# Early Exp activation in the scalar engine's image-prompt norm step

A Trainium2 kernel in raw Bass, reviewed for correctness before it was run.

## The reference

~~~python
import numpy as np
import jax
import jax.numpy as jnp
def _softmax(x, axis=-1):
    return jax.nn.softmax(x, axis=axis)
def _gelu(x):
    return jax.nn.gelu(x, approximate=True)
def _silu(x):
    return jax.nn.silu(x)
def _sigmoid(x):
    return jax.nn.sigmoid(x)
def _layernorm(x, axis=-1, eps=1e-05):
    m = jnp.mean(x, axis=axis, keepdims=True)
    v = jnp.var(x, axis=axis, keepdims=True)
    return (x - m) / jnp.sqrt(v + eps)
def _scatter_add(tgt, idx, src, axis=0):
    return tgt.at[idx].add(src)
def _segment_sum(src, seg, n):
    return jax.ops.segment_sum(src, seg, n)
kernel_name = 'mk_xattn_seq_d2_seqx_r4_21ef65'
def setup_inputs(seed: int=0):
    np.random.seed(seed)
    _w = jnp.asarray
    def _rec_inputs():
        import jax
        import jax.numpy as jnp
        _rk = jax.random.key(seed)
        x = -0.000719 + 1.001 * jax.random.normal(jax.random.fold_in(_rk, 1), (4, 512, 320), jnp.float32)
        _lenS = 512 - jax.random.randint(jax.random.fold_in(_rk, 7), (4,), 0, max(1, 512 // 4) + 1, jnp.int32)
        _lenS2 = 1024 - jax.random.randint(jax.random.fold_in(_rk, 8), (4,), 0, max(1, 1024 // 4) + 1, jnp.int32)
        _ctx_2048P = jax.random.normal(jax.random.fold_in(_rk, 11), (4, 16, 512), jnp.float32)
        _ctx_2048c = jax.random.dirichlet(jax.random.fold_in(_rk, 511), 0.3 * jnp.ones((16,), jnp.float32), (4, 1024))
        _ctx_2048t = jnp.einsum('bsk,bkd->bsd', _ctx_2048c, _ctx_2048P)
        _ctx_2048t = _ctx_2048t * jax.lax.rsqrt(jnp.mean(jnp.square(_ctx_2048t)) + 1e-12) * 0.953939
        ctx_2048 = 0.00257118 + 0.99863 * (_ctx_2048t + 0.3 * jax.random.normal(jax.random.fold_in(_rk, 611), (4, 1024, 512), jnp.float32))
        fside_S_0 = jax.random.uniform(jax.random.fold_in(_rk, 12), (512,), jnp.float32, 0.0, 0.999706)
        return (x, ctx_2048, fside_S_0)
    x, ctx_2048, fside_S_0 = _rec_inputs()
    def _L0_xattn_setup():
        import jax, jax.numpy as jnp
        import numpy as np
        HEADS = 20
        NUM_TOKENS = 4
        IP_SCALE = 1.0
        SEM_SCALE = 0.5
        RESCALE = 1.0
        EPS = 1e-12
        def _l2norm(x, axis=-1):
            n = jnp.sqrt(jnp.sum(x * x, axis=axis, keepdims=True))
            return x / jnp.maximum(n, EPS)
        key = jax.random.key(seed)
        ks = jax.random.split(key, 10)
        B, S, C = (2, 256, 320)
        T, E = (81, 512)
        inp = {'hidden_states': jax.random.normal(ks[0], (B, S, C), jnp.float32), 'encoder_hidden_states': jax.random.normal(ks[1], (B, T, E), jnp.float32), 'spatial_mask': jax.random.uniform(ks[2], (S,), jnp.float32), 'W_q': jax.random.normal(ks[3], (C, C), jnp.float32) * C ** (-0.5), 'W_k': jax.random.normal(ks[4], (E, C), jnp.float32) * E ** (-0.5), 'W_v': jax.random.normal(ks[5], (E, C), jnp.float32) * E ** (-0.5), 'W_k_ip': jax.random.normal(ks[6], (E, C), jnp.float32) * E ** (-0.5), 'W_v_ip': jax.random.normal(ks[7], (E, C), jnp.float32) * E ** (-0.5), 'W_out': jax.random.normal(ks[8], (C, C), jnp.float32) * C ** (-0.5), 'b_out': jnp.zeros((C,), jnp.float32)}
        return inp
    _L0_xattn_all = _L0_xattn_setup()
    _L0_xattn_in = {k: v for k, v in _L0_xattn_all.items() if k in ('W_q', 'W_k', 'W_v', 'W_k_ip', 'W_v_ip', 'W_out', 'b_out')}
    del _L0_xattn_all
    def _L1_xattn_setup():
        import jax, jax.numpy as jnp
        import numpy as np
        NUM_HEADS = 20
        TEXT_LEN = 77
        IP_SCALE = 1.0
        def _attend(q, k, v, sm_scale):
            scores = jnp.einsum('bhsd,bhld->bhsl', q, k) * sm_scale
            probs = jax.nn.softmax(scores, axis=-1)
            return jnp.einsum('bhsl,bhld->bhsd', probs, v)
        def _split_heads(x, h):
            b, s, c = x.shape
            return x.reshape(b, s, h, c // h).transpose(0, 2, 1, 3)
        def _merge_heads(x):
            b, h, s, d = x.shape
            return x.transpose(0, 2, 1, 3).reshape(b, s, h * d)
        key = jax.random.key(seed)
        ks = jax.random.split(key, 8)
        B, S, C, CC, L = (8, 1024, 320, 512, TEXT_LEN + 4)
        sd_q = 1.0 / np.sqrt(C)
        sd_kv = 1.0 / np.sqrt(CC)
        return {'hidden_states': jax.random.normal(ks[0], (B, S, C), jnp.float32), 'encoder_hidden_states': jax.random.normal(ks[1], (B, L, CC), jnp.float32), 'Wq': jax.random.normal(ks[2], (C, C), jnp.float32) * sd_q, 'Wk': jax.random.normal(ks[3], (C, CC), jnp.float32) * sd_kv, 'Wv': jax.random.normal(ks[4], (C, CC), jnp.float32) * sd_kv, 'Wk_ip': jax.random.normal(ks[5], (C, CC), jnp.float32) * sd_kv, 'Wv_ip': jax.random.normal(ks[6], (C, CC), jnp.float32) * sd_kv, 'Wo': jax.random.normal(ks[7], (C, C), jnp.float32) * sd_q, 'bo': jnp.zeros((C,), jnp.float32)}
    _L1_xattn_all = _L1_xattn_setup()
    _L1_xattn_in = {k: v for k, v in _L1_xattn_all.items() if k in ('Wq', 'Wk', 'Wv', 'Wk_ip', 'Wv_ip', 'Wo', 'bo')}
    del _L1_xattn_all
    return {'x': x, 'ctx_2048': ctx_2048, 'fside_S_0': fside_S_0, 'L0_xattn_W_q': _L0_xattn_in['W_q'], 'L0_xattn_W_k': _L0_xattn_in['W_k'], 'L0_xattn_W_v': _L0_xattn_in['W_v'], 'L0_xattn_W_k_ip': _L0_xattn_in['W_k_ip'], 'L0_xattn_W_v_ip': _L0_xattn_in['W_v_ip'], 'L0_xattn_W_out': _L0_xattn_in['W_out'], 'L0_xattn_b_out': _L0_xattn_in['b_out'], 'L1_xattn_Wq': _L1_xattn_in['Wq'], 'L1_xattn_Wk': _L1_xattn_in['Wk'], 'L1_xattn_Wv': _L1_xattn_in['Wv'], 'L1_xattn_Wk_ip': _L1_xattn_in['Wk_ip'], 'L1_xattn_Wv_ip': _L1_xattn_in['Wv_ip'], 'L1_xattn_Wo': _L1_xattn_in['Wo'], 'L1_xattn_bo': _L1_xattn_in['bo']}
def reference(x, ctx_2048, fside_S_0, L0_xattn_W_q, L0_xattn_W_k, L0_xattn_W_v, L0_xattn_W_k_ip, L0_xattn_W_v_ip, L0_xattn_W_out, L0_xattn_b_out, L1_xattn_Wq, L1_xattn_Wk, L1_xattn_Wv, L1_xattn_Wk_ip, L1_xattn_Wv_ip, L1_xattn_Wo, L1_xattn_bo):
    import jax
    import jax.numpy as jnp
    def _L0_xattn_ref(hidden_states, encoder_hidden_states, spatial_mask, W_q, W_k, W_v, W_k_ip, W_v_ip, W_out, b_out):
        import jax, jax.numpy as jnp
        import numpy as np
        HEADS = 20
        NUM_TOKENS = 4
        IP_SCALE = 1.0
        SEM_SCALE = 0.5
        RESCALE = 1.0
        EPS = 1e-12
        def _l2norm(x, axis=-1):
            n = jnp.sqrt(jnp.sum(x * x, axis=axis, keepdims=True))
            return x / jnp.maximum(n, EPS)
        B, S, C = hidden_states.shape
        H = HEADS
        Dh = C // H
        attn_scale = Dh ** (-0.5)
        residual = hidden_states
        text_ehs = encoder_hidden_states[:, :-NUM_TOKENS]
        ip_ehs = encoder_hidden_states[:, -NUM_TOKENS:]
        def heads(x):
            return x.reshape(B, -1, H, Dh).transpose(0, 2, 1, 3)
        q = heads(hidden_states @ W_q)
        k_t = heads(text_ehs @ W_k)
        v_t = heads(text_ehs @ W_v)
        scores_t = jnp.einsum('bhsd,bhtd->bhst', q, k_t) * attn_scale
        probs_t = jax.nn.softmax(scores_t, axis=-1)
        text_out = jnp.einsum('bhst,bhtd->bhsd', probs_t, v_t)
        text_out = text_out.transpose(0, 2, 1, 3).reshape(B, S, C)
        k_ip = heads(ip_ehs @ W_k_ip)
        v_ip = heads(ip_ehs @ W_v_ip)
        attn_scores = jnp.einsum('bhsd,bhnd->bhsn', q, k_ip) * attn_scale
        qsem = jnp.einsum('bhst,bte->bhse', probs_t, text_ehs)
        qsem = _l2norm(qsem)
        ip_n = _l2norm(ip_ehs)
        sem = jnp.einsum('bhse,bne->bhsn', qsem, ip_n)
        sem = jax.lax.stop_gradient(sem)
        fused = attn_scores + SEM_SCALE * sem
        probs_ip = jax.nn.softmax(fused, axis=-1)
        probs_ip = probs_ip * spatial_mask[None, None, :, None]
        ip_out = jnp.einsum('bhsn,bhnd->bhsd', probs_ip, v_ip)
        ip_out = ip_out.transpose(0, 2, 1, 3).reshape(B, S, C)
        out = text_out + IP_SCALE * ip_out
        out = out @ W_out + b_out
        out = out + residual
        return out / RESCALE
    def _L1_xattn_ref(hidden_states, encoder_hidden_states, Wq, Wk, Wv, Wk_ip, Wv_ip, Wo, bo):
        import jax, jax.numpy as jnp
        import numpy as np
        NUM_HEADS = 20
        TEXT_LEN = 77
        IP_SCALE = 1.0
        def _attend(q, k, v, sm_scale):
            scores = jnp.einsum('bhsd,bhld->bhsl', q, k) * sm_scale
            probs = jax.nn.softmax(scores, axis=-1)
            return jnp.einsum('bhsl,bhld->bhsd', probs, v)
        def _split_heads(x, h):
            b, s, c = x.shape
            return x.reshape(b, s, h, c // h).transpose(0, 2, 1, 3)
        def _merge_heads(x):
            b, h, s, d = x.shape
            return x.transpose(0, 2, 1, 3).reshape(b, s, h * d)
        residual = hidden_states
        B, S, C = hidden_states.shape
        H = NUM_HEADS
        D = C // H
        sm_scale = 1.0 / jnp.sqrt(jnp.asarray(D, hidden_states.dtype))
        text = encoder_hidden_states[:, :TEXT_LEN, :]
        ip = encoder_hidden_states[:, TEXT_LEN:, :]
        q = _split_heads(hidden_states @ Wq.T, H)
        k = _split_heads(text @ Wk.T, H)
        v = _split_heads(text @ Wv.T, H)
        out_text = _merge_heads(_attend(q, k, v, sm_scale))
        k_ip = _split_heads(ip @ Wk_ip.T, H)
        v_ip = _split_heads(ip @ Wv_ip.T, H)
        out_ip = _merge_heads(_attend(q, k_ip, v_ip, sm_scale))
        out = out_text + IP_SCALE * out_ip
        out = out @ Wo.T + bo
        return out + residual
    x = _L0_xattn_ref(x, ctx_2048, fside_S_0, L0_xattn_W_q, L0_xattn_W_k, L0_xattn_W_v, L0_xattn_W_k_ip, L0_xattn_W_v_ip, L0_xattn_W_out, L0_xattn_b_out)
    x = _L1_xattn_ref(x, ctx_2048, L1_xattn_Wq, L1_xattn_Wk, L1_xattn_Wv, L1_xattn_Wk_ip, L1_xattn_Wv_ip, L1_xattn_Wo, L1_xattn_bo)
    return x
_drawn_inputs = setup_inputs
def setup_inputs(seed=0):
    import zlib
    import numpy as np
    out = dict(_drawn_inputs(seed))
    spreads = {'L0_xattn_b_out': (0.0, 0.1), 'L1_xattn_bo': (0.0, 0.1)}
    factors = {}
    for name, (base, spread) in spreads.items():
        noise = np.random.default_rng([zlib.crc32(name.encode()), seed]).standard_normal(out[name].shape)
        drawn = base * np.exp(spread * noise) if base else spread * noise
        out[name] = jnp.asarray(drawn.astype(out[name].dtype))
    for name, factor in factors.items():
        out[name] = (out[name] * factor).astype(out[name].dtype)
    return out
~~~

## The kernel before

This version produced NaN or inf:

~~~text
NonfiniteError: dt.float32@ip_n_set:[[8, 128], [1, 1]]_acted has 128 nonfinite elements, 100%
~~~

Parts that the change does not touch are left out, as marked.

~~~python
import math
from collections import Counter, deque
from contextlib import ExitStack
import concourse.bass as bass
from concourse import mybir
ALU = mybir.AluOpType
ACT = mybir.ActivationFunctionType
F32 = mybir.dt.float32
F32R = mybir.dt.float32r
BF16 = mybir.dt.bfloat16
AX_X = mybir.AxisListType.X
P = 128
HEADS = 20
GROUP = 2
RING = 5
EPS = 1e-12
LOWEST = -3.0e38
SEM_SCALE = 0.5
LAG_UNITS = 124
WINDOW = 4
PRODUCTS = 6
IP, TEXT1 = 4, 77
KEY_EDGE = (IP, TEXT1)
Q_RUNS = ((0, 3, 0), (3, 5, 1), (5, 6, 2))
K_RUNS = ((0, 3), (3, 5), (5, 6))
VH = 22
VCOLS = 2 * VH
SEG = 256
V_SLOTS = 2
V1 = 33
CTX_COL = 17
SUM_COL = (16, 32)
P_SLOTS = 4
E_SLOTS = 3
SPACING = 2
BACKLOG = 5
MAX_SPAN = {"lead": (8, 4), "woven": (12, 9), "tail": (8, 14)}
ROWS_BEHIND = {"lead": 1, "woven": 3, "tail": 6}
BATCHES, PARTS = 4, 2
B, SQ, D, E, T = BATCHES * PARTS, 512 // PARTS, 320, 512, 1024
DH = D // HEADS
SCALE = float(DH) ** -0.5
NM = -(-D // P)
NE = E // P
NT = T // P
ST = SQ // P
HS = HEADS * ST
NG = HEADS // GROUP
MW = [min(P, D - P * m) for m in range(NM)]
UNITS = [(layer, b) for layer in range(2) for b in range(B)]
UNIT_KEYS = 2
NU = NT // UNIT_KEYS
LAST = 2 * B - 1
BLOCKS = [(P * m // DH, (P * m + MW[m]) // DH) for m in range(NM)]
PER_GROUP = GROUP * NU
LAST_LOWS = PER_GROUP
# ... lines 57 to 651 left out
def cross_attention_pair(nc, a, out):
# ... lines 653 to 683 left out
    with ctx:
        def sb(name, shape, dt=F32):
            return ctx.enter_context(nc.sbuf_tensor(name, shape, dt))
        def psum(name):
            return ctx.enter_context(nc.psum_tensor(name, [P, 512], F32))
        def sem(name):
            return ctx.enter_context(nc.semaphore(name))
        def scratch(name, shape, dt):
            return nc.dram_tensor(name, shape, dt, kind="Internal").ap()
# ... lines 693 to 725 left out
        MR = GROUP * ST
# ... lines 727 to 743 left out
        one_of = sb("one_of", [P, 4])
        exp_table = sb("exp_table", [P, 1])
        val_raw = sb("val_raw", [P, 4, VCOLS])
        ip_sq = sb("ip_sq", [P, NE, IP])
        ip_n = sb("ip_n", [P, 2, IP])
        ip_rep = sb("ip_rep", [P, NE, HEADS, IP])
        v_block = sb("v_block", [HEADS * IP, 2, D])
# ... lines 751 to 753 left out
        FUSED, TURNED = HS * IP, NM * SQ
# ... lines 755 to 757 left out
        acc_all = ctx.enter_context(nc.psum_tensor("acc", [P, 4, 512], F32))
# ... lines 759 to 895 left out
        COMBINED = (4, 8)
        LOW_SPLITS = {"wq_split_lo": "wq_split", "x_split_lo": "x_split", "wo_split_lo": "wo_split"}
        SPLITS = {"wq_split": ("wq", w_q_raw, w_q, wq_nth), "x_split": ("x", x_raw, x_in, x_nth), "wo_split": ("wo", w_o_raw, w_o, wo_nth)}
        LOADED = {"wq": s_wq, "x": s_x, "wo": s_wo}
# ... lines 900 to 1054 left out
                elif kind == "k":
                    _, u, m, half, k = s
                    layer, w, t0 = UNITS[u][0], MW[m], 512 * half
                    key = ("k", u, m, half)
                    lo, hi = columns_of(key)
                    if k == 0:
                        if m == 0:
                            e.wait_ge(s_ctx[half], 16 * (kv_unit_nth[u] + 1))
                        if m == 0 and half == 0:
                            e.wait_ge(s_wk[layer], 16 * wk_nth[layer, u])
                        bank_free(*key)
                    mm = e.matmul(bank[bank_of[key]][0:w, lo:hi], (w_ip if layer else w_text)[:, k, P * m:P * m + w], ctx_t[:, k, t0 + lo:t0 + hi],
                                  start=(k == 0), stop=(k == NE - 1))
                    if k == NE - 1:
                        mm.then_inc(s_bg, 1)
                elif kind == "edge":
                    _, u, m, k = s
                    layer, w = UNITS[u][0], MW[m]
                    key = ("edge", u, m)
                    lo, hi = columns_of(key)
                    if k == 0:
                        e.wait_ge(s_edge, 16 * (B // PARTS) * (edge_nth[u] + 1))
                        e.wait_ge(s_wk[1 - layer], 16 * wk_nth[1 - layer, u])
                        bank_free(*key)
                    mm = e.matmul(bank[bank_of[key]][0:w, lo:hi], (w_text if layer else w_ip)[:, k, P * m:P * m + w], edge_ctx[layer][:, k, :],
                                  start=(k == 0), stop=(k == NE - 1))
                    if k == NE - 1:
                        mm.then_inc(s_bg, 1)
                elif kind == "ip_norm":
                    u = s[1]
                    e.wait_ge(s_ipsq, ip_nth[u] + 1)
                    e.wait_ge(s_mem, 3)
                    bg = bank_free(*s)
                    for k in range(NE):
                        mm = e.matmul(bg[:, 0:IP], ones[:], ip_sq[:, k, :], start=(k == 0), stop=(k == NE - 1))
                    mm.then_inc(s_bg, 1)
                elif kind == "ip_values":
                    u = s[1]
                    e.wait_ge(s_iprep, ip_nth[u] + 1)
                    e.wait_ge(s_wv, 32 * (v_unit_nth[u] + 1))
                    bg = bank_free(*s)
                    for k in range(NE):
                        mm = e.matmul(bg[0:HEADS * IP, 0:D], ip_rep[:, k, :, :].rearrange("p h n -> p (h n)"),
                                      v_weights(u)[1][:, k, :], start=(k == 0), stop=(k == NE - 1))
                    mm.then_inc(s_bg, 1)
                elif kind == "v":
                    _, u, blk, k = s
                    layer = UNITS[u][0]
                    text = layer == 0 or blk == NT
                    c = 0 if blk == NT else blk
                    w = P
                    cols = D + IP if layer == 0 else D
                    key = ("v", u, blk)
                    if k == 0:
                        if blk == 0:
                            e.wait_ge(s_wv, 32 * (v_unit_nth[u] + 1))
                            if layer == 0:
                                e.wait_ge(s_ipsc, 3 * ip_nth[u] + 3)
                        bank_free(*key)
                    wt = v_weights(u)[0 if text else 1]
                    mm = e.matmul(bank[bank_of[key]][0:w, 0:cols], ctx_t[:, k, c * P:c * P + w], wt[:, k, 0:cols],
                                  start=(k == 0), stop=(k == NE - 1))
                    if k == NE - 1:
                        mm.then_inc(s_bg, 1)
                elif kind == "turn_head":
                    _, u, h = s
                    w, side = 2 * V1, h % 2
                    e.wait_ge(s_out, rows_out[("l1_rows", head_end[u, h])])
                    bg = bank_free(*s)
                    for st in range(ST):
                        mm = e.transpose(bg[:, st * P:st * P + w], out_rows[0:w, side, st * P:(st + 1) * P], ident[0:w, 0:w])
                    mm.then_inc(s_bg, 1)
                elif kind == "probs_rows":
                    u = s[1]
                    e.wait_ge(s_fp, 4 * close0[u] + 4)
                    bg = bank_free(*s)
                    for st in range(ST):
                        mm = e.transpose(bg[0:HEADS * IP, st * P:(st + 1) * P], fused[:, st * HEADS * IP:(st + 1) * HEADS * IP], ident[:])
                    mm.then_inc(s_bg, 1)
                elif kind == "turn":
                    _, u, m, k = s
                    layer, b = UNITS[u]
                    w = MW[m]
                    key = ("turn", u, m)
                    if k == 0:
                        e.wait_ge(s_comb, comb_base[u] + (5 * (m + 1) if u == LAST else COMBINED[layer]))
                        if layer == 0:
                            e.wait_ge(*out_of_psum[job["probs_rows", u]])
                        bank_free(*key)
                    bg = bank[bank_of[key]]
                    fl = [attn[:, st, :, :].rearrange("p h d -> p (h d)")[:, P * m:P * m + w] for st in range(ST)]
                    if layer == 1:
                        for st in range(ST):
                            mm = e.transpose(bg[0:w, st * P:(st + 1) * P], fl[st], ident[:])
                        mm.then_inc(s_bg, 1)
                    elif k == 0:
                        e.matmul(bg[0:w, 0:SQ], v_block[:, batch_of(u) % 2, P * m:P * m + w], probs_t, start=True, stop=True)
                    else:
                        st = k - 1
                        mm = e.matmul(bg[0:w, st * P:(st + 1) * P], fl[st], ident[:], start=False, stop=True, skip_group_check=True)
                        if st == ST - 1:
                            mm.then_inc(s_bg, 1)
                elif kind == "finish":
                    _, u, m, k = s
                    layer, w, key = UNITS[u][0], MW[m], ("finish", u, m)
                    if u == LAST and m == 0:
                        e.wait_ge(*out_of_psum[job["turn", u, k]])
                    if k == 0:
                        if u < LAST:
                            e.wait_ge(*out_of_psum[job["turn", u, NM - 1]])
                        e.wait_ge(s_lo["wo"], 2 * wo_nth[u] + 2)
                        bank_free(*key)
                    for i, (wj, oj) in enumerate(((0, 0), (1, 0), (0, 1))):
                        mm = e.matmul(bank[bank_of[key]][0:w, 0:SQ], w_o[wj][0:MW[k], k, P * m:P * m + w], o_t[oj][0:MW[k], k, :],
                                      start=k == 0 and i == 0, stop=k == NM - 1 and i == 2)
                    if k == NM - 1:
                        mm.then_inc(s_bg, 1)
                if kind == "mix" and s[2] == 1 and s[3] == 1 and chunks[s[1]][3] == NU - 1:
                    heads_passed += 1
        @block.scalar
        def _(e):
            sq_count = 0
            for s in o.steps:
                kind = s[0]
                if kind == "score":
                    n = s[1]
                    ps, es = n % P_SLOTS, n % E_SLOTS
                    bank_s = score[n]
                    e.wait_ge(s_score, n + 1)
                    if n >= E_SLOTS:
                        m = n - E_SLOTS
                        e.wait_ge(s_low[on_pool[m]], low_nth[m])
                    e.activation(prob[:, es, :], bank_s[:, :], ACT.Exp, scale=SCALE)
                    if n >= P_SLOTS:
                        e.wait_ge(s_main, n - P_SLOTS + 1)
                    e.activation(prob_hi[:, ps, :], bank_s[:, :], ACT.Exp, scale=SCALE).then_inc(s_exp, 1)
                elif kind == "mix":
                    n, s2, k = s[1:]
                    g, u, h, r = chunks[n]
                    if r == NU - 1 and k == 1:
                        t0 = VCOLS * (1 - h % GROUP)
                        if s2 == 0:
                            e.wait_ge(s_acc, sq_count // 2 + 1)
                        else:
                            e.wait_ge(s_main, n + 1)
                        at = 0 if h % GROUP == 0 else SEG
                        if sq_count >= 4:
                            e.wait_ge(s_values, sq_count - 3)
                        e.activation(val_raw[:, sq_count % 4, :], acc[2 * s2 + v_turn[g] % 2][:, at:at + VCOLS], ACT.Copy).then_inc(s_copied, 1)
                        if sq_count:
                            e.wait_ge(s_sq, sq_count)
                        e.activation(squares.rearrange("p (x y) -> p x y", x=2),
                                     acc_all[:, 2 * s2:2 * s2 + 2, t0:t0 + SEG], ACT.Square,
                                     accum_out=sum_sq[:, u % 2, s2, h:h + 1]).then_inc(s_sq, 1)
                        sq_count += 1
                elif kind in SPLITS:
                    name, raw, (hi, lo), nth_of = SPLITS[kind]
                    u = s[1]
                    if name == "x" and UNITS[u][0] == 1:
                        raw = x_res
                        e.wait_ge(*out_of_psum[job["finish", u - B, NM - 1]])
                    else:
                        e.wait_ge(LOADED[name], 16 * NM * ((unit_nth if name == "x" else nth_of)[u] + 1))
                    if note[s] >= 0:
                        e.wait_ge(s_bg, note[s] + 1)
                    for h, f in zip(rows_of_chunks(hi), rows_of_chunks(raw)):
                        e.activation(h, f, ACT.Copy).then_inc(s_hi[name], 1)
                elif kind == "max_rows":
                    g = s[1]
                    layer, slot = UNITS[seq[g][0]][0], ring_of(g)
                    rows = slice(96, 96 + 3 * (layer + 1))
                    e.wait_ge(s_bg, job[s] + 1)
                    e.activation(q_ring[rows, slot, :, :].rearrange("p j t -> p (j t)"), bank[bank_of[s]][rows, :], ACT.Copy).then_inc(s_rows, 1)
                elif kind == "tokens":
                    _, b, c = s
                    e.wait_ge(s_tok[c % 2], 16 * (NT // 2 * b + c // 2 + 1))
                    if b:
                        e.wait_ge(s_main, tok_last[b - 1, c] + 1)
                    e.activation(tok_v[:, c, :, VCOLS:VCOLS + SEG], tok_stage[:, c % 2, :].rearrange("p (x y) -> p x y", x=2),
                                 ACT.Copy).then_inc(s_tokhi, 1)
                elif kind == "v_first":
                    i = v_nth["v", 0, s[1]]
                    e.wait_ge(s_v1, i + 1)
                    e.wait_ge(s_v2, i + 1)
                    e.wait_ge(s_v3, i + 1)
                    for j in range(GROUP):
                        at = j * (VCOLS + SEG)
                        e.activation(tok_v[:, s[1], 0, at:at + VCOLS], v_stage.bitcast(F32)[:, i % 2, j, :], ACT.Copy).then_inc(s_first_v, 1)
                elif kind == "l1_rows":
                    n = s[1]
                    g, u, h, c = chunks[n]
                    e.wait_ge(s_main, n + 1)
                    if s in out_side_free:
                        e.wait_ge(s_bg, out_side_free[s] + 1)
                    e.activation(out_rows[0:2 * V1, h % 2, :], bank[out_name[u, h]][0:2 * V1, 0:SQ], ACT.Copy).then_inc(s_out, 1)
                elif kind == "ip_norm":
                    u = s[1]
                    e.wait_ge(*out_of_psum[job[s]])
                    e.activation(ip_n[:, 1, :], ip_n[:, 0, :], ACT.Sqrt).then_inc(s_ip_root, 1)
                    if u == 0:
                        e.activation(exp_table[:], ip_n[:, 0, 0:1], ACT.Exp)
                elif kind == "fuse_root":
                    u = s[1]
                    e.wait_ge(s_sq, ST * heads0[head_end[u, HEADS - 1] + 1])
                    e.activation(small[:, 3, :], sum_sq[:, u % 2, :, :].rearrange("p s h -> p (s h)"), ACT.Sqrt).then_inc(s_f_root, 1)
                elif kind == "fuse_probs" and s[2] == 0:
                    e.wait_ge(s_fx, 9 * close0[s[1]] + 9)
                    e.activation(fused, fused, ACT.Exp).then_inc(s_f_exp, 1)
        @block.vector
        def _(e):
            for s in o.steps:
                kind = s[0]
                if kind == "row_const":
                    e.wait_ge(s_row_f, 32)
                    for layer in range(2):
                        e.tensor_copy(k_ring[0:6, RING - 1, layer, :], row_const_f[layer]).then_inc(s_row_cast, 1)
                elif kind == "constants":
                    e.memset(ones[:], 1.0).then_inc(s_mem, 1)
                    e.memset(ones_col[:], 1.0).then_inc(s_mem, 1)
                    e.memset(out_rows[:], 0.0).then_inc(s_mem, 1)
                    e.memset(one_of[:, 0:4:3], 0.0)
                    e.memset(one_of[:, 1:3], 1.0).then_inc(s_mem, 1)
                    e.memset(v_stage.bitcast(F32)[:], 0.0).then_inc(s_mem, 1)
                    e.memset(row_parts[:], 0.0).then_inc(s_mem, 1)
                    e.memset(max_parts[:, 1, :, :, 1], LOWEST).then_inc(s_mem, 1)
                elif kind == "constant_parts":
                    e.wait_ge(s_const, 64)
                    e.tensor_scalar(text_rows[:], ip_rows[:], -1.0, 1.0, ALU.mult, ALU.add).then_inc(s_mem, 1)
                    e.tensor_copy(ident_bf[:], ident[:]).then_inc(s_mem, 1)
                elif kind == "low":
                    n = s[1]
                    if not on_pool[n]:
                        ps, es = n % P_SLOTS, n % E_SLOTS
                        e.wait_ge(s_exp, n + 1)
                        e.tensor_tensor(prob_lo[:, ps, :], prob[:, es, :], prob_hi.bitcast(F32)[:, ps, :],
                                        ALU.subtract).then_inc(s_low[0], 1)
                elif kind == "split":
                    _, u, m, key, i = s
                    w, (lo, hi) = MW[m], columns_of(key)
                    f = part_f[0:w, i % 2, lo:hi]
                    e.wait_ge(s_bg, job[key] + 1)
                    if i >= 2:
                        e.wait_ge(s_part[i % 2], part_waits[i])
                    e.tensor_copy(f, bank[bank_of[key]][0:w, lo:hi]).then_inc(s_free, 1)
                elif kind == "split_hi":
                    _, u, m, key, i = s
                    w, (lo, hi) = MW[m], columns_of(key)
                    e.wait_ge(*out_of_psum[job[key]])
                    e.tensor_copy(part_bf[0:w, i % 2, 0, lo:hi], part_f[0:w, i % 2, lo:hi]).then_inc(s_h0, 1)
                elif kind == "lower":
                    _, u, m, key, i = s
                    w, (lo, hi) = MW[m], columns_of(key)
                    e.wait_ge(s_r, i + 1)
                    e.tensor_copy(part_bf[0:w, i % 2, 1, lo:hi], part_r[0:w, i % 2, lo:hi]).then_inc(s_h1, 1)
                elif kind == "ip_squares":
                    u = s[1]
                    ip_cols = ctx_t[:, :, T - IP:T]
                    for i in range(2):
                        e.wait_ge(s_ctx[i], 16 * (kv_unit_nth[u] + 1))
                    e.tensor_tensor(ip_sq[:], ip_cols, ip_cols, ALU.mult).then_inc(s_ipsq, 1)
                    e.tensor_copy(ip_rep[:], ip_cols.rearrange("p c (o n) -> p c o n", o=1).broadcast_to([P, NE, HEADS, IP])).then_inc(s_iprep, 1)
                elif kind == "ip_norm":
                    u = s[1]
                    e.wait_ge(s_bg, job[s] + 1)
                    e.tensor_copy(ip_n[:, 0, :], bank[bank_of[s]][:, 0:IP]).then_inc(s_free, 1)
                elif kind == "ip_scale":
                    u = s[1]
                    i0 = 3 * ip_nth[u]
                    e.wait_ge(s_ip_root, ip_nth[u] + 1)
                    e.tensor_scalar(ip_n[:, 0, :], ip_n[:, 1, :], EPS, None, ALU.max).then_inc(s_ipsc, 1)
                    e.wait_ge(s_ipsc, i0 + 1)
                    e.reciprocal(ip_n[:, 1, :], ip_n[:, 0, :]).then_inc(s_ipsc, 1)
                    e.wait_ge(s_ipsc, i0 + 2)
                    if u:
                        e.wait_ge(s_bg, note[s] + 1)
                    e.tensor_tensor(v_weights(u)[0][:, :, D:D + IP], ctx_t[:, :, T - IP:T],
                                    ip_n[:, 1:2, :].broadcast_to([P, NE, IP]), ALU.mult).then_inc(s_ipsc, 1)
                elif kind == "ip_values":
                    u = s[1]
                    e.wait_ge(s_bg, job[s] + 1)
                    if ip_nth[u] == 0:
                        e.wait_ge(s_const, 64)
                    e.tensor_tensor(v_block[:, batch_of(u) % 2, :], bank[bank_of[s]][0:HEADS * IP, 0:D], head_block[:], ALU.mult).then_inc(s_free, 1)
                elif kind == "v" and s[3] == NE - 1:
                    _, u, blk, _ = s
                    key = ("v", u, blk)
                    i = v_nth[key]
                    layer = UNITS[u][0]
                    w = P
                    n = D + IP if layer == 0 else D
                    f = v_f[0:w, i % 2, :]
                    one = ones_col if layer == 0 or 0 < blk < NT else (ip_rows if blk == 0 else text_rows)
                    e.wait_ge(s_bg, job[key] + 1)
                    if i >= 2:
                        e.wait_ge(s_vout[i % 2], 16 * (i // 2))
                    if 2 <= i < NT + 2:
                        e.wait_ge(s_first_v, 2 * (i - 1))
                    if i == 0:
                        e.wait_ge(s_const, 64)
                        e.wait_ge(s_mem, 6)
                    e.tensor_scalar(f[:, 0:n], bank[bank_of[key]][0:w, 0:n], one[0:w, 0:1], None, ALU.mult).then_inc(s_free, 1)
                elif kind == "v_hi":
                    _, u, blk = s
                    key = ("v", u, blk)
                    i = v_nth[key]
                    f = v_f[:, i % 2, :]
                    e.wait_ge(*out_of_psum[job[key]])
                    if UNITS[u][0] == 1:
                        e.tensor_copy(v_stage[:, i % 2, :, 0:DH], f[:, 0:D].rearrange("p (h d) -> p h d", d=DH)).then_inc(s_v1, 1)
                    else:
                        v4 = v_pairs[:, i % 2]
                        e.tensor_copy(v4[:, :, 1:3, 0:DH], f[:, 0:D].rearrange("p (x j d) -> p x j d", j=2, d=DH)).then_inc(s_v1, 1)
                        ctx_ip = f[:, D:D + IP].rearrange("p (a b n) -> p a b n", a=1, b=1).broadcast_to([P, HEADS // 2, 2, IP])
                        e.tensor_copy(v4[:, :, 1:3, CTX_COL:CTX_COL + IP], ctx_ip).then_inc(s_vc, 1)
                elif kind == "v_rest":
                    _, u, blk = s
                    key = ("v", u, blk)
                    i = v_nth[key]
                    one = ones_col if 0 < blk < NT else (ip_rows if blk == 0 else text_rows)
                    if UNITS[u][0] == 1:
                        e.tensor_copy(v_stage[:, i % 2, :, 2 * DH:2 * DH + 1],
                                      one[:, 0:1].rearrange("p (a b) -> p a b", a=1).broadcast_to([P, HEADS, 1])).then_inc(s_v2, 1)
                    else:
                        v4, v4f = v_pairs[:, i % 2], v_pairs.bitcast(F32)[:, i % 2]
                        ctx_ip = v_f[:, i % 2, D:D + IP].rearrange("p (a b n) -> p a b n", a=1, b=1).broadcast_to([P, HEADS // 2, 2, IP])
                        e.tensor_copy(v4[:, :, :, DH], one_of[:].rearrange("p (a k) -> p a k", a=1).broadcast_to([P, HEADS // 2, 4]))
                        e.wait_ge(s_vc, vc_nth[key] + 1)
                        e.tensor_tensor(v4[:, :, 0:4:3, CTX_COL:CTX_COL + IP], ctx_ip, v4f[:, :, 1:3, CTX_COL:CTX_COL + IP], ALU.subtract).then_inc(s_v2, 1)
                elif kind == "values":
                    n, s2 = s[1:]
                    g, u, h, r = chunks[n]
                    turn = ST * heads0[n] + s2
                    e.wait_ge(s_copied, turn + 1)
                    if h == 0 and comb_here[s]:
                        e.wait_ge(s_comb, comb_here[s])
                    e.tensor_reduce(heads_out[0][:, s2, h, :], val_raw[:, turn % 4, :].rearrange("p (k v) -> p v k", k=2),
                                    AX_X, ALU.add).then_inc(s_values, 1)
                elif kind == "max":
                    _, g, j, st, half = s
                    u, gi = seq[g]
                    layer = UNITS[u][0]
                    bg = bank[bank_of[s]]
                    mp = max_parts[:, layer, j, st, :]
                    e.wait_ge(s_bg, job[s] + 1)
                    if j == 0 and st == 0 and half == 0 and g in same_before:
                        e.wait_ge(s_mx, 2 * nth["neg", same_before[g]] + 2)
                    if layer == 0 and half == 0:
                        e.tensor_reduce(mp[:, 0:1], bg[:, 0:512], AX_X, ALU.max).then_inc(s_free, 1)
                    elif layer == 0:
                        e.tensor_reduce(mp[:, 1:2], bg[:, 0:512 - IP], AX_X, ALU.max)
                        e.tensor_copy(ip_scores[:, u % 2, st, gi * GROUP + j, :], bg[:, 512 - IP:512]).then_inc(s_free, 1)
                    elif half == 0:
                        e.tensor_reduce(mp[:, 0:1], bg[:, 0:TEXT1], AX_X, ALU.max)
                        e.tensor_reduce(mp[:, 2:3], bg[:, TEXT1:512], AX_X, ALU.max).then_inc(s_free, 1)
                    else:
                        e.tensor_reduce(mp[:, 3:4], bg[:, 0:512], AX_X, ALU.max).then_inc(s_free, 1)
                elif kind == "neg":
                    g = s[1]
                    layer = UNITS[seq[g][0]][0]
                    mp = max_parts[:, layer, :, :, :].rearrange("p j s k -> p (j s) k")
                    e.wait_ge(*out_of_psum[job["max", g, GROUP - 1, ST - 1, 1]])
                    if g in same_before:
                        e.wait_ge(s_bg, job["max_rows", same_before[g]] + 1)
                    if nth[s] == 0:
                        e.wait_ge(s_mem, 9)
                    part = row_parts[:, layer, :, 96:96 + 3 * (layer + 1)].rearrange("p r (k i) -> p i k r", i=3)
                    values = mp[:, :, 0:2 * layer + 2].rearrange("p r (k i) -> p k r i", k=layer + 1)
                    e.tensor_reduce(neg_pairs[:, layer, 0, 0:layer + 1, :, 0], values, AX_X, ALU.max, negate=True).then_inc(s_mx, 1)
                    e.tensor_reduce(part[:, 0], values, AX_X, ALU.max, negate=True).then_inc(s_mx, 1)
                elif kind == "neg_parts":
                    g = s[1]
                    layer = UNITS[seq[g][0]][0]
                    i0 = 5 * nth[s]
                    part = row_parts[:, layer, :, 96:96 + 3 * (layer + 1)].rearrange("p r (k i x) -> p i k r x", i=3, x=1)
                    value, rest = neg_pairs[:, layer, 0, 0:layer + 1], neg_pairs[:, layer, 1, 0:layer + 1]
                    e.wait_ge(s_mx, 2 * nth["neg", g] + 2)
                    e.tensor_reduce(value[:, :, :, 1], part[:, 0], AX_X, ALU.max, negate=True).then_inc(s_parts, 1)
                    e.wait_ge(s_parts, i0 + 1)
                    e.tensor_reduce(rest[:, :, :, 0], value, AX_X, ALU.add).then_inc(s_parts, 1)
                    e.wait_ge(s_parts, i0 + 2)
                    e.tensor_reduce(part[:, 1, :, :, 0], rest[:, :, :, 0:1], AX_X, ALU.max).then_inc(s_parts, 1)
                    e.wait_ge(s_parts, i0 + 3)
                    e.tensor_reduce(rest[:, :, :, 1], part[:, 1], AX_X, ALU.max, negate=True).then_inc(s_parts, 1)
                    e.wait_ge(s_parts, i0 + 4)
                    e.tensor_reduce(value[:, :, :, 0], rest, AX_X, ALU.add).then_inc(s_parts, 1)
                    e.wait_ge(s_parts, i0 + 5)
                    e.tensor_reduce(part[:, 2, :, :, 0], value[:, :, :, 0:1], AX_X, ALU.max).then_inc(s_neg, 1)
                elif kind == "turn_head":
                    _, u, h = s
                    src = bank[bank_of[s]][:, 0:SQ].rearrange("p (s v) -> p s v", v=P)
                    ho = heads_out[1]
                    if h == 0 and comb_here[s]:
                        e.wait_ge(s_comb, comb_here[s])
                    e.wait_ge(s_bg, job[s] + 1)
                    both = src[:, :, 0:2 * V1].rearrange("p s (w v) -> p s w v", w=2)
                    e.tensor_reduce(ho[:, :, h, 0:2 * DH].rearrange("p s (w d) -> p s w d", w=2),
                                    both[:, :, :, 0:2 * DH].rearrange("p s w (k d) -> p s w d k", k=2), AX_X, ALU.add)
                    e.tensor_copy(ho[:, :, h, SUM_COL[1]:SUM_COL[1] + 2], both[:, :, :, 2 * DH]).then_inc(s_free, 1)
                elif kind == "combine":
                    _, u, piece = s
                    layer = UNITS[u][0]
# ... lines 1456 to 1780 left out
def kernel(**inputs):
# ... lines 1782 to 1786 left out
    B, S, D = x.shape
    T = c.shape[1]
# ... lines 1789 to 1809 left out
    aps = {k: nc.dram_tensor(f"in_{k}", v.shape, F32, kind="ExternalInput").ap() for k, v in arrays.items()}
    out = nc.dram_tensor("out_T", (B, D, S), F32, kind="ExternalOutput").ap()
# ... lines 1812 to 1815 left out
~~~

## The change

After the first unit's square root, the scalar engine runs one throwaway Exp, so that the Exp activation table is already loaded when the first score chunk arrives. The result goes to `exp_table` and is not used. The Exp reads a column of `ip_n` that is already written, and the change sets the scale to zero so that the function always evaluates exp(0) = 1 whatever the norm is.

~~~diff
--- before.py
+++ after.py
@@ -1251,9 +1251,9 @@
                     u = s[1]
                     e.wait_ge(*out_of_psum[job[s]])
                     e.activation(ip_n[:, 1, :], ip_n[:, 0, :], ACT.Sqrt).then_inc(s_ip_root, 1)
                     if u == 0:
-                        e.activation(exp_table[:], ip_n[:, 0, 0:1], ACT.Exp)
+                        e.activation(exp_table[:], ip_n[:, 0, 0:1], ACT.Exp, scale=0.0)
                 elif kind == "fuse_root":
                     u = s[1]
                     e.wait_ge(s_sq, ST * heads0[head_end[u, HEADS - 1] + 1])
                     e.activation(small[:, 3, :], sum_sq[:, u % 2, :, :].rearrange("p s h -> p (s h)"), ACT.Sqrt).then_inc(s_f_root, 1)
~~~

## The check

The check is the build for the chip, then a run in the instruction-level simulator with its race detector on. The run must end, and the outputs must be finite and agree with the reference within bounds. The ways it can end:

A. it passes
B. a data race: two accesses to the same memory (SBUF, PSUM or DRAM) that nothing orders, a PSUM bank conflict among them
C. a semaphore race: a wait that different increments can meet, or an increment or clear that is not ordered with a wait and can change what the wait sees
D. deadlock or hang: instructions wait on each other for ever, whether the build finds the cycle, the simulator stops, or the run times out
E. NaN or inf turns up in an output or on the way
F. wrong values: finite, but they differ from the reference by more than the check allows
G. a read of memory that was never written or still holds another tile's data, or an access out of bounds
H. the build refuses the kernel: no space, an operand or instruction that the hardware rules do not allow, or a check of the builder such as low-precision accumulation
I. the chip stops the program with an error

## The review, before the run

**The earlier failure.** The failing pattern `[[8, 128], [1, 1]]` on `ip_n` is `ip_n[:, 0, 0:1]`: row length 2 × 4 = 8, one column. At that point it holds the squared norm of a 512-wide context token, about 512, because the context has mean square near 1. In fp32, exp overflows above about 88, so all 128 partitions became inf. ScalarE computes func(scale * in + bias), so `scale=0.0` with no bias gives exp(0) = 1. The input is finite and 0 × 512 is exactly 0. This overflow is gone.

**Input written before the read.** ScalarE waits on `out_of_psum[job[s]]`, the evacuation of the ip_norm bank. VectorE's `tensor_copy(ip_n[:, 0, :], ...)` raises `s_free` for it. Both Sqrt and Exp therefore read written data.

**Output.** `exp_table` is [128, 1] fp32. The only visible access is this write, made once under `u == 0`. No visible code reads it, so the missing increment does no harm on the output side.

**Sqrt against Exp on ScalarE.** Sqrt writes `ip_n[:, 1, :]` and Exp reads `ip_n[:, 0, 0:1]`. The ranges are disjoint, and two reads of slot 0 do not conflict.

**Exp against VectorE's next write (least trusted place).** ScalarE's order for u = 0 is:
1. Sqrt reads slot 0, writes slot 1, and does `.then_inc(s_ip_root, 1)`.
2. Exp reads slot 0, column 0, with no increment.

VectorE's `ip_scale` does `e.wait_ge(s_ip_root, ip_nth[u] + 1)`, which is `>= 1` for the first unit. It then runs `e.tensor_scalar(ip_n[:, 0, :], ip_n[:, 1, :], EPS, None, ALU.max)`, which overwrites the column Exp reads.

The value 1 is reached when Sqrt completes. Exp comes after Sqrt in program order, so that increment says nothing about Exp's read. A ScalarE read and a VectorE write of the same 4 bytes on 128 partitions are left without an edge. The Trainium skill's architecture overview says engines run in parallel and synchronise only through semaphores. Its ScalarE page gives about 2.7 µs for a switch of table set, and Sqrt and Exp have different sets. The window on the chip is therefore wide.

Zero scale makes the value harmless: exp(0 × 512) and exp(0 × 22.6) are both 1. It does not remove the read, so a detector that works on accesses still sees it.

**Could another edge close it?** A later ScalarE increment would cover Exp if VectorE saw it before `ip_scale`, directly or through PE. The file relies on such cover elsewhere: the `prob` write has no increment and is covered by the following `prob_hi` one. It would need steps between `ip_norm` and `ip_scale` of unit 0 in `o.steps` that carry a ScalarE result to VectorE, such as a split or a score. The step order is in the omitted part. The visible `ip_scale` code waits only on `s_ip_root` and `s_ipsc`, and `note[s]` is skipped for u = 0.

The file waits even for same-engine dependences (`s_ipsc` i0 + 1 and i0 + 2, and `s_sq` around `squares`). This suggests a detector that demands explicit edges.

**Semaphore counts.** `s_ip_root` still rises once per norm and `s_ipsc` three times. The change adds no increment or wait, so there is no new deadlock or semaphore race.

**Build.** An immediate scale is an ordinary operand, as `scale=SCALE` shows. Shapes match at [128, 1], and no PSUM is touched.

**Numerics.** `exp_table` feeds no visible output. The rest of the arithmetic is unchanged, though the previous run stopped early and proves nothing about later steps.

Closing it would take moving `s_ip_root` to the last read, or using an input that nobody rewrites.

Chances: A 27, B 64, C 1, D 2, E 2, F 2, G 1, H 1, I 0.

Forecast: B.

## The result

The version failed with a data race.

~~~text
RaceCondition: Single-core race (core 0)
WRITE(ip_n) without proper synchronization with prior op READ(ip_n) which is Activation instruction #6, but this WRITE is only synchronized with Activation instructions through #5.
Prior Instruction I-32325 : ACT Activation out=[dt.float32@exp_table_set:[[1, 128], [1, 1]]] in=[dt.float32@ip_n_set:[[8, 128], [1, 1]], 0, 0, 0] func=ActivationFunctionType.Exp 
Current Instruction I-41504 : DVE TensorScalarPtr wait:S[ip_norm_root]>=1 out=[dt.float32@ip_n_set:[[8, 128], [1, 4]]] in=[dt.float32@ip_n_set+4:[[8, 128], [1, 4]], 0.000000000001] op0=AluOpType.max reverse0=False op1=AluOpType.bypass reverse1=False apply_transpose=False is_tensor_scalar_addr=False is_scalar_tensor_tensor=False is_tensor_tensor_scan=False negate_second_output=False  update:S[ip_scale_steps]++1
~~~

## The repair

A later version passed the same check. Against the failing version:

~~~diff
--- before.py
+++ after.py
@@ -1246,19 +1246,20 @@
                     e.wait_ge(s_main, n + 1)
                     if s in out_side_free:
                         e.wait_ge(s_bg, out_side_free[s] + 1)
                     e.activation(out_rows[0:2 * V1, h % 2, :], bank[out_name[u, h]][0:2 * V1, 0:SQ], ACT.Copy).then_inc(s_out, 1)
                 elif kind == "ip_norm":
                     u = s[1]
                     e.wait_ge(*out_of_psum[job[s]])
                     e.activation(ip_n[:, 1, :], ip_n[:, 0, :], ACT.Sqrt).then_inc(s_ip_root, 1)
                     if u == 0:
-                        e.activation(exp_table[:], ip_n[:, 0, 0:1], ACT.Exp, scale=0.0)
+                        e.wait_ge(s_mem, 2)
+                        e.activation(exp_table[:], ones_col[:], ACT.Exp, scale=0.0)
                 elif kind == "fuse_root":
                     u = s[1]
                     e.wait_ge(s_sq, ST * heads0[head_end[u, HEADS - 1] + 1])
                     e.activation(small[:, 3, :], sum_sq[:, u % 2, :, :].rearrange("p s h -> p (s h)"), ACT.Sqrt).then_inc(s_f_root, 1)
                 elif kind == "fuse_probs" and s[2] == 0:
                     e.wait_ge(s_fx, 9 * close0[s[1]] + 9)
                     e.activation(fused, fused, ACT.Exp).then_inc(s_f_exp, 1)
         @block.vector
         def _(e):
~~~

## Why

The fault is one read on ScalarE that is not covered by the increment VectorE waits for before it overwrites the data. For the first unit the code does this:

`e.activation(ip_n[:, 1, :], ip_n[:, 0, :], ACT.Sqrt).then_inc(s_ip_root, 1)`
`e.activation(exp_table[:], ip_n[:, 0, 0:1], ACT.Exp, scale=0.0)`

The increment of `s_ip_root` sits on Sqrt. Exp follows in the same queue, reads column 0 of slot 0 of `ip_n`, and increments nothing.

VectorE's `ip_scale` step waits with `e.wait_ge(s_ip_root, ip_nth[u] + 1)`. The tool prints that wait as `wait:S[ip_norm_root]>=1`, so it is the first norm. The next instruction is `e.tensor_scalar(ip_n[:, 0, :], ip_n[:, 1, :], EPS, None, ALU.max)`, which writes all four columns of slot 0. Column 0 is among them.

The possible order of events is:
1. Sqrt completes and `s_ip_root` becomes 1.
2. VectorE passes its wait and starts to overwrite slot 0.
3. Exp may still be waiting, or reading, when that happens.

The message says the same in numbers. Exp is Activation #6, and the write is synchronised only through #5. Nothing stands between Sqrt and Exp in the step, so #5 is Sqrt. The message also closes the review's open question: no other step between the two gives VectorE a later ScalarE result.

`scale=0.0` cured the earlier fault, the infinite exp of a squared norm. It changes the value computed, not the access made. The version before had the same read with the same missing order, but its run stopped at the nonfinite value first.

The repair changes the input to `ones_col[:]`. In the printed code that buffer is written only by `e.memset(ones_col[:], 1.0).then_inc(s_mem, 1)` and is otherwise only read. With no later writer in the printed code, nothing there can race with Exp's read once it follows the memset. In this step only Sqrt on ScalarE now reads slot 0 before VectorE's overwrite, and `s_ip_root` covers Sqrt. The unordered pair of accesses is gone, so this is a cure and does not merely silence the check.

`e.wait_ge(s_mem, 2)` orders the new read after its write. In the `constants` step the memset of `ones` brings `s_mem` to 1 and that of `ones_col` brings it to 2. The wait may be redundant. PE's `ip_norm` step waits for `s_mem` at 3, and ScalarE waits for the evacuation of that bank. No run shows the repair without the wait.

The `scale=0.0` that stays in the repaired line has nothing to do with the race. With an input of 1.0 the Exp would be finite without it as well (not run).

Moving the `s_ip_root` increment from Sqrt to Exp for the first unit should also order the pair, at the price of holding `ip_scale` until Exp is done (not run).

## On a chip

The order would be missing on a chip too, but the printed code gives it no way to spoil a number: both values that Exp could read, the squared norm and the clamped norm, are finite, zero times either is 0, and no printed line reads `exp_table`. By the code, then, only the checker objects here, although the Trainium skill ("Trainium Architecture — The Big Picture") counts unsynchronised access to the same memory as a real hazard in general.

## The review in hindsight

The forecast was right, and so were the place and the mechanism. The deciding step was "Exp comes after Sqrt in program order, so that increment says nothing about Exp's read", joined to the `tensor_scalar` that overwrites the same column behind a wait of 1.

The review also separated value from access: zero scale "does not remove the read". That kept the cured overflow from being taken for a cured kernel.

It left 27 for a pass because a later ScalarE increment might have reached VectorE through steps whose order is left out. That doubt was fair, and only the run settled it. Of the two ways out it offered, "using an input that nobody rewrites" is the one the repair took. No real flaw stands out.

## What to carry to other kernels

When an instruction is added behind one that carries the semaphore increment, list everything the new instruction reads and writes, and look for the conflicting accesses to each buffer, on the same engine too, the next writer of each input among them. An increment attached to an instruction fires when that instruction completes, and says nothing about the one that follows in the queue. A result that is thrown away, or an input multiplied by zero, is still an access to order. For a dummy operation, a constant buffer that nobody rewrites leaves no later writer of the input to order; check that its initialisation is ordered before the read, and that the output disturbs nothing.
